# A change to a kernel

A Trainium2 kernel in Tile for eight cores. Each change is traced through the code before it is run; then its result is given, and at the end why.

## The inputs

From the reference program:

~~~python
kernel_name = 'mk_decoder_preln_d1_seqx_r4_ea51df'
~~~

The reference program's inputs, by name, type and shape, before any split over the cores:

~~~text
x: bfloat16 [4, 1024, 256]
ctx_1024: bfloat16 [4, 64, 256]
L0_attn_W_qkv: bfloat16 [256, 768]
L0_attn_b_qkv: bfloat16 [768]
L0_attn_W_out: bfloat16 [256, 256]
L0_attn_b_out: bfloat16 [256]
L0_xattn_Wq: bfloat16 [256, 256]
L0_xattn_bq: bfloat16 [256]
L0_xattn_Wk: bfloat16 [256, 256]
L0_xattn_bk: bfloat16 [256]
L0_xattn_Wv: bfloat16 [256, 256]
L0_xattn_bv: bfloat16 [256]
L0_xattn_Wo: bfloat16 [256, 256]
L0_xattn_bo: bfloat16 [256]
L0_ffn_W_fc: bfloat16 [1024, 256]
L0_ffn_ln_w: bfloat16 [1024]
L0_ffn_ln_b: bfloat16 [1024]
L0_ffn_W_proj: bfloat16 [256, 1024]
~~~

## The kernel

This version passes the check below.

~~~python
import numpy as np
import concourse.bass as bass
from concourse import mybir
F32 = mybir.dt.float32
BF16 = mybir.dt.bfloat16
ACTF = mybir.ActivationFunctionType
ALU = mybir.AluOpType
AXX = mybir.AxisListType.X
P = 128
E = 256
H = 16
D = 16
HID = 1024
LN_EPS = 1e-5
ALL8 = ("core_a", "core_b", "hbm")
def input_shard_spec():
    return {
        "x": (("core_a", "core_b"), "hbm", None),
        "ctx_1024": (("core_a", "core_b"), None, None),
        "L0_ffn_W_fc": (ALL8, None),
        "L0_ffn_W_proj": (None, ALL8),
        "L0_ffn_ln_w": (ALL8,),
        "L0_ffn_ln_b": (ALL8,),
    }
def peer(arm, src_rank, dst_rank):
    from concourse.libnrt import PhysicalAddress, get_dma_mask_from_physical, logical_to_physical_core_id
    base = arm.logical - arm.logical % 8
    src = logical_to_physical_core_id(base + src_rank, arm.node_id_4)
    dst = logical_to_physical_core_id(base + dst_rank, arm.node_id_4)
    pa = PhysicalAddress.from_phys(dst, node_id=arm.node_id_4)
    return pa.pnc, pa.rid, get_dma_mask_from_physical(src, dst)
def kernel(tc, ins, outs):
    from contextlib import ExitStack
    with ExitStack() as st:
        build(tc, ins, outs[0], st)
def build(tc, ins, out, st):
    nc = tc.nc
    V, A, T, G = nc.vector, nc.scalar, nc.tensor, nc.gpsimd
    cpool = st.enter_context(tc.tile_pool(name="const", bufs=1))
    wpool = st.enter_context(tc.tile_pool(name="work", bufs=2))
    ppool = st.enter_context(tc.tile_pool(name="probs", bufs=8))
    psS = st.enter_context(tc.tile_pool(name="psS", bufs=2, space=bass.MemoryType.PSUM))
    psO = st.enter_context(tc.tile_pool(name="psO", bufs=1, space=bass.MemoryType.PSUM))
    psX = st.enter_context(tc.tile_pool(name="psX", bufs=1, space=bass.MemoryType.PSUM))
    psM = st.enter_context(tc.tile_pool(name="psM", bufs=2, space=bass.MemoryType.PSUM))
    def misc(shape, dt=F32):
        return psM.tile(shape, dt, name="misc")
    def bigp(shape):
        return psS.tile(shape, F32, name="S")
    def const(shape, dt, name):
        return cpool.tile(shape, dt, name=name)
    A.preload_act_table_set("natural_log_exp_and_others")
    xv = ins["x"][0].rearrange("(p t) d -> p t d", t=4)
    xt = [const([P, n, E], BF16, f"xt{i}") for i, n in enumerate((1, 1, 2))]
    xs = [xt[0][:, 0, :], xt[1][:, 0, :], xt[2][:, 0, :], xt[2][:, 1, :]]
    hm = np.zeros((P, 136), np.float32)
    hm[:, :128] = np.eye(P)
    for p in range(P):
        hm[p, 128 + p // 16] = 1.0
    import ml_dtypes
    cst_d = nc.inline_tensor(hm.astype(ml_dtypes.bfloat16), name="cst_d")
    cst = const([P, 136], BF16, "cst")
    ident = cst[:, 0:128]
    wq = ins["L0_attn_W_qkv"][:, :].rearrange("(k p) n -> p k n", p=P)
    wqkv = [const([P, 2, E], BF16, f"wqkv{i}") for i in range(3)]
    rows = const([1, 3, E], BF16, "rows")
    nc.sync.dma_start(out=xt[0][:], in_=xv[:, 0:1, :])
    A.dma_start(out=wqkv[0][:], in_=wq[:, :, 0:256])
    nc.sync.dma_start(out=cst[:], in_=cst_d[:, :])
    bqc = const([P, 2], BF16, "bqc")
    A.dma_start(out=bqc[:], in_=ins["L0_attn_b_qkv"][0:256].rearrange("(c p) -> p c", p=P))
    nc.sync.dma_start(out=xt[1][:], in_=xv[:, 1:2, :])
    A.dma_start(out=wqkv[1][:], in_=wq[:, :, 256:512])
    nc.sync.dma_start(out=xt[2][:], in_=xv[:, 2:4, :])
    nc.sync.dma_start(out=wqkv[2][:], in_=wq[:, :, 512:768])
    epsc = const([P, 1], F32, "epsc")
    V.memset(epsc[:], LN_EPS)
    mhalf = const([P, 2], F32, "mhalf")
    V.memset(mhalf[:], -0.5)
    ones_row = const([1, P], BF16, "ones_row")
    V.memset(ones_row[:], 1.0)
    ones_b = const([P, P], BF16, "ones_b")
    V.memset(ones_b[:], 1.0)
    ones_f = const([P, P], F32, "ones_f")
    V.memset(ones_f[:], 1.0)
    scr = const([P, 512], BF16, "scr")
    V.memset(scr[:], 0.0)
    b2row = const([P, E], BF16, "b2row")
    V.memset(b2row[:], 0.0)
    bqf = const([P, 2], F32, "bqf")
    KV = [const([P, 2, 528], BF16, f"KV{g}") for g in range(4)]
    for g in range(2):
        V.memset(KV[g][:, :, 256:528].rearrange("p s (h e) -> p s h e", e=17)[:, :, :, 16:17], 16.0)
    def Kap(t, c):
        return KV[t // 2][:, t % 2, c * P:(c + 1) * P]
    def Vap(t):
        return KV[t // 2][:, t % 2, 256:528].rearrange("p (h e) -> p h e", e=17)
    mask8 = const([P, 8, P], BF16, "mask8")
    xnT = [const([P, 2, P], BF16, f"xnT{u}") for u in range(4)]
    Qm = [const([P, 2, 8, P], BF16, f"Qm{u}") for u in range(4)]
    QT = [const([P, 2, P], BF16, f"QT{u}") for u in range(4)]
    def rstd_pool(var, n):
        ve = wpool.tile([P, n], F32, name="ln_ve")
        V.tensor_scalar(ve[:], var, LN_EPS, None, ALU.add)
        rs = wpool.tile([P, n], F32, name="ln_rs")
        G.tensor_tensor(rs[:], ve[:], mhalf[:, :n], ALU.pow)
        return rs
    def stats(t, mv):
        bs = wpool.tile([P, 6], F32, name="u_bs")
        V.bn_stats(bs[:], xs[t])
        V.bn_aggr(mv, bs[:])
    def rstd_act(mv, n):
        lg = wpool.tile([P, n], F32, name="u_lg")
        A.activation(lg[:], mv, ACTF.Ln, bias=epsc[:])
        rs = wpool.tile([P, n], F32, name="u_rs")
        A.activation(rs[:], lg[:], ACTF.Exp, scale=-0.5)
        return rs
    def unit_norm(t, mean, rs):
        xn = wpool.tile([P, E], BF16, name="u_xn")
        V.tensor_scalar(xn[:], xs[t], mean, rs, ALU.subtract, ALU.mult)
        return xn
    def unit_T(t, xn):
        tp = misc([P, 2, P], BF16)
        for k in range(2):
            T.transpose(tp[:, k, :], xn[:, k * P:(k + 1) * P], ident)
        V.tensor_copy(xnT[t][:], tp[:])
    def unit_q(t, q):
        for c in range(2):
            for k in range(2):
                T.matmul(q[:, c * P:(c + 1) * P], lhsT=wqkv[0][:, k, c * P:(c + 1) * P], rhs=xnT[t][:, k, :],
                         start=(k == 0), stop=(k == 1))
    def unit_k(t, kk):
        for c in range(2):
            for k in range(2):
                T.matmul(kk[:, c * P:(c + 1) * P], lhsT=wqkv[1][:, k, c * P:(c + 1) * P], rhs=xnT[t][:, k, :],
                         start=(k == 0), stop=(k == 1))
    def unit_v(t):
        v = misc([P, E])
        for k in range(2):
            T.matmul(v[:], lhsT=xnT[t][:, k, :], rhs=wqkv[2][:, k, :], start=(k == 0), stop=(k == 1))
        V.tensor_copy(Vap(t)[:, :, 0:16], v[:].rearrange("p (h d) -> p h d", d=16))
    def qmask(u, c, j):
        hs = slice(j * 4, j * 4 + 4)
        V.tensor_tensor(Qm[u][:, c, hs, :], QT[u][:, c, :].unsqueeze(1).to_broadcast([P, 4, P]),
                        mask8[:, hs, :], ALU.mult)
    def load_w(name):
        t = const([P, 2, E], BF16, "w_" + name)
        nc.sync.dma_start(out=t[:], in_=ins[name][:, :].rearrange("(k p) n -> p k n", p=P))
        return t
    fcs = const([P, E], BF16, "fcs")
    nc.sync.dma_start(out=fcs[:], in_=ins["L0_ffn_W_fc"][:, :])
    pjs = const([P, 2, P], BF16, "pjs")
    nc.sync.dma_start(out=pjs[:], in_=ins["L0_ffn_W_proj"][:, :].rearrange("(k p) h -> p k h", p=P))
    wout = load_w("L0_attn_W_out")
    ctxt = const([64, E], BF16, "ctxt")
    nc.sync.dma_start(out=ctxt[:], in_=ins["ctx_1024"][0])
    wk2 = load_w("L0_xattn_Wk")
    wq2 = load_w("L0_xattn_Wq")
    wv2 = load_w("L0_xattn_Wv")
    wo2 = load_w("L0_xattn_Wo")
    cols = const([P, 6], BF16, "cols")
    lnwb = const([P, 2], BF16, "lnwb")
    G.dma_start(out=cols[:, 0:2], in_=ins["L0_attn_b_qkv"][512:768].rearrange("(c p) -> p c", p=P))
    G.dma_start(out=rows[:, 1, :], in_=ins["L0_attn_b_out"][:].unsqueeze(0))
    G.dma_start(out=lnwb[:, 0:1], in_=ins["L0_ffn_ln_w"][:].unsqueeze(1))
    G.dma_start(out=lnwb[:, 1:2], in_=ins["L0_ffn_ln_b"][:].unsqueeze(1))
    def late_loads():
        G.dma_start(out=cols[:, 2:4], in_=ins["L0_xattn_bv"][:].rearrange("(c p) -> p c", p=P))
        G.dma_start(out=cols[:, 4:6], in_=ins["L0_xattn_bq"][:].rearrange("(c p) -> p c", p=P))
        G.dma_start(out=rows[:, 2, :], in_=ins["L0_xattn_bo"][:].unsqueeze(0))
    W = {}
    def transpose_w(src, name):
        dst = const([P, 2, E], BF16, name)
        tp = misc([P, 2, E], BF16)
        for o in range(2):
            for k in range(2):
                T.transpose(tp[:, k, o * P:(o + 1) * P], src[:, o, k * P:(k + 1) * P], ident)
        V.tensor_copy(dst[:], tp[:])
        return dst
    def prep_x():
        lr = const([P, 2, P], BF16, "lr")
        sc = const([P, 2], F32, "bsc")
        V.tensor_scalar(sc[:], cols[:, 0:2], 1.0 / 16.0, None, ALU.mult)
        for k in range(2):
            V.tensor_scalar(lr[:, k, :], ones_b[:], sc[:, k:k + 1], None, ALU.mult)
        yield
        bp = misc([P, E])
        for k in range(2):
            T.matmul(bp[:], lhsT=lr[:, k, :], rhs=wout[:, k, :], start=(k == 0), stop=False)
        T.matmul(bp[:], lhsT=ones_row[:], rhs=rows[:, 1, :], start=False, stop=True)
        b1 = const([P, E], F32, "b1")
        V.tensor_copy(b1[:], bp[:])
        W["b1"] = b1
        yield
        ctxT = const([P, 2, 2, 64], BF16, "ctxT")
        ctp = misc([P, 2, 64], BF16)
        for k in range(2):
            T.transpose(ctp[:, k, :], ctxt[:, k * P:(k + 1) * P], cst[0:64, 0:64])
        V.tensor_copy(ctxT[:], ctp[:].unsqueeze(2).to_broadcast([P, 2, 2, 64]))
        yield
        wkT = transpose_w(wk2, "wkT")
        yield
        K2m = const([P, 2, 8, 64], BF16, "K2m")
        k2 = misc([P, 2, 64])
        for c in range(2):
            for k in range(2):
                T.matmul(k2[:, c, :], lhsT=wkT[:, k, c * P:(c + 1) * P], rhs=ctxT[:, k, 0, :],
                         start=(k == 0), stop=(k == 1))
        k2s = const([P, 2, 64], BF16, "k2s")
        V.tensor_copy(k2s[:], k2[:])
        for c in range(2):
            V.tensor_tensor(K2m[:, c], k2s[:, c, :].unsqueeze(1).to_broadcast([P, 8, 64]),
                            mask8[:, :, 0:64], ALU.mult)
            yield
        W["A"] = const([P, 2, 2, 512], BF16, "A2")
        for c in range(2):
            for k in range(2):
                ap = misc([P, 512])
                T.matmul(ap[:], lhsT=wq2[:, c, k * P:(k + 1) * P], rhs=K2m[:, c].rearrange("p h m -> p (h m)"),
                         start=True, stop=True)
                V.tensor_copy(W["A"][:, k, c, :], ap[:])
                yield
        W["Aok"] = 1
        cb = misc([P, 8])
        for pr in range(8):
            c, g = pr // 4, pr % 4
            T.matmul(cb[:, pr:pr + 1], lhsT=K2m[:, c, 2 * g:2 * g + 2, :], rhs=cols[:, 4 + c:5 + c],
                     start=True, stop=True)
        cbs = const([P, 8], F32, "cbs")
        V.tensor_copy(cbs[:], cb[:])
        yield
        wvT = transpose_w(wv2, "wvT")
        yield
        ecb = const([P, 8], F32, "ecb")
        A.activation(ecb[:], cbs[:], ACTF.Exp, scale=0.25)
        yield
        v2 = misc([P, E])
        for k in range(2):
            T.matmul(v2[:], lhsT=ctxT[:, k, :, :], rhs=wvT[:, k, :], start=(k == 0), stop=(k == 1))
        v2v = v2[:].rearrange("p (pr two d) -> p pr two d", two=2, d=16)
        for i in range(2):
            hs = slice(64 * i, 64 * i + 64)
            V.tensor_tensor(V2x[hs, :, i, 0:16], v2v[hs, :, i, :],
                            ecb[hs].unsqueeze(2).to_broadcast([64, 8, 16]), ALU.mult)
            V.tensor_copy(V2x[hs, :, i, 16:17], ecb[hs].unsqueeze(2))
        yield
        W["woT"] = transpose_w(wo2, "woT")
        yield
        bp = misc([1, E])
        for k in range(2):
            T.matmul(bp[:], lhsT=cols[:, 2 + k:3 + k], rhs=W["woT"][:, k, :], start=(k == 0), stop=False)
        T.matmul(bp[:], lhsT=ones_row[0:1, 0:1], rhs=rows[:, 2, :], start=False, stop=True)
        V.tensor_copy(b2row[0:1, :], bp[:])
        W["b2"] = b2row
        yield
    V2x = const([P, 8, 2, 17], BF16, "V2x")
    xb = const([P, 4, E], BF16, "xb")
    asum = const([P, 2], F32, "asum")
    gall = const([P, 8, 2], F32, "gall")
    wsh = const([P, 770], BF16, "wsh")
    wts = const([P, 8, 770], BF16, "wts")
    lnwf = const([P, 2], F32, "lnwf")
    def prep_pool():
        G.memset(V2x[:], 0.0)
        G.memset(wsh[:, 512:513], 1.0)
        G.memset(wsh[:, 513:514], -1.0)
        G.tensor_copy(lnwf[:], lnwb[:])
        yield
        while "b1" not in W:
            yield
        for t in range(4):
            G.tensor_tensor(xb[:, t, :], xs[t], W["b1"][:], ALU.add)
            yield
        W["xb"] = 1
    def prep_f(cc):
        V.tensor_reduce(asum[:, 0:1], fcs[:], AXX, ALU.add, apply_absolute_value=True)
        V.tensor_reduce(asum[:, 1:2], pjs[:].rearrange("p a b -> p (a b)"), AXX, ALU.add, apply_absolute_value=True)
        cc.remote_dma_broadcast_einops(gall[:].rearrange("p r w -> p r w"), asum[:], remote_sem=cc.sems[2],
                                       repeat="R p f -> S p R f")
        cc.wait_inc(cc.sems[2], 16, acquire=[gall[:]])
        for _ in range(14):
            yield
        gsum = const([P, 2], F32, "gsum")
        V.tensor_reduce(gsum[:], gall[:].rearrange("p r w -> p w r"), AXX, ALU.add)
        yield
        gm = misc([P, 2])
        T.matmul(gm[:], lhsT=ones_f[:], rhs=gsum[:], start=True, stop=True)
        thr = const([P, 2, 2], F32, "thr")
        V.tensor_scalar(thr[:, :, 0], gm[:], 1.0 / (HID * E), 1e-6, ALU.mult, ALU.add)
        V.tensor_scalar(thr[:, :, 1], thr[:, :, 0], -0.5, None, ALU.mult)
        V.tensor_scalar(thr[:, :, 0], thr[:, :, 0], 0.5, None, ALU.mult)
        yield
        tern = []
        for wi, w in enumerate((fcs[:], pjs[:].rearrange("p a b -> p (a b)"))):
            ta = const([P, E], BF16, f"ta{wi}")
            tb = const([P, E], BF16, f"tb{wi}")
            V.tensor_scalar(ta[:], w, thr[:, wi, 1:2], 1.0, ALU.is_ge, ALU.subtract)
            V.tensor_scalar(tb[:], w, thr[:, wi, 0:1], None, ALU.is_gt)
            V.tensor_tensor(tb[:], tb[:], ta[:], ALU.add)
            tern.append(tb)
            yield
        yield
        tp = misc([P, 2, 2, P], BF16)
        for wi in range(2):
            for k in range(2):
                T.transpose(tp[:, wi, k, :], tern[wi][:, k * P:(k + 1) * P], ident)
        V.tensor_copy(wsh[:, 0:256], tp[:, 0])
        wp0 = const([P, E], BF16, "wp0")
        V.tensor_copy(wp0[:], tp[:, 1])
        yield
        G.tensor_scalar(wsh[:, 256:512], wp0[:], lnwf[:, 0:1], None, ALU.mult)
        G.tensor_scalar(wsh[:, 514:770], wp0[:], lnwf[:, 1:2], None, ALU.mult)
        cc.remote_dma_broadcast_einops(wts[:], wsh[:], remote_sem=cc.sems[3], repeat="R p f -> S p R f")
        cc.wait_inc(cc.sems[3], 16, acquire=[wts[:]])
        for _ in range(24):
            yield
        for nm, o in (("cs", 256), ("c0", 514)):
            cs = misc([P, E])
            for t in range(8):
                T.matmul(cs[:], lhsT=ones_b[:], rhs=wts[:, t, o:o + 256], start=(t == 0), stop=(t == 7))
                if t % 2 == 1:
                    yield
            W[nm] = const([P, E], F32, nm + "f")
            V.tensor_copy(W[nm][:], cs[:])
            yield
    def normalise(O):
        Ov = O[:, 0:272].rearrange("p (h e) -> p h e", e=17)
        r = wpool.tile([P, H], F32, name="rl")
        V.reciprocal(r[:], Ov[:, :, 16])
        ao = wpool.tile([P, E], BF16, name="ao")
        V.tensor_tensor(ao[:].rearrange("p (h d) -> p h d", d=16), Ov[:, :, 0:16],
                        r[:].unsqueeze(2).to_broadcast([P, H, D]), ALU.mult)
        return ao
    def evac(dst, src, tail):
        if tail:
            A.activation(dst, src, ACTF.Copy)
        else:
            V.tensor_copy(dst, src)
    def transpose_act(src, name, tail):
        tp = misc([P, 2, P], BF16)
        for k in range(2):
            T.transpose(tp[:, k, :], src[:, k * P:(k + 1) * P], ident)
        dst = wpool.tile([P, 2, P], BF16, name=name)
        evac(dst[:], tp[:], tail)
        return dst
    def ln_stats(src):
        bs = wpool.tile([P, 6], F32, name="c_bs")
        mv = wpool.tile([P, 2], F32, name="c_mv")
        V.bn_stats(bs[:], src)
        V.bn_aggr(mv[:], bs[:])
        return mv, rstd_pool(mv[:, 1:2], 1)
    def ln_norm(src, mv, rs):
        xn = wpool.tile([P, E], BF16, name="c_xn")
        V.tensor_scalar(xn[:], src, mv[:, 0:1], rs[:], ALU.subtract, ALU.mult)
        return xn
    xn3T = [const([P, 2, P], BF16, f"xn3T{b}") for b in range(4)]
    x2c = [const([P, E], F32, f"x2c{b}") for b in range(4)]
    yout = [const([P, E], BF16, f"yout{b}") for b in range(4)]
    def chain(b, O):
        ao = normalise(O)
        yield
        aoT = transpose_act(ao, "aoT", False)
        while "xb" not in W:
            yield
        yield
        X = psX.tile([P, E], F32, name="X")
        T.matmul(X[:], lhsT=ident, rhs=xb[:, b, :], start=True, stop=False, skip_group_check=True)
        for k in range(2):
            T.matmul(X[:], lhsT=aoT[:, k, :], rhs=wout[:, k, :], start=False, stop=(k == 1), skip_group_check=True)
        mv, rs = ln_stats(X[:])
        yield
        xn = ln_norm(X[:], mv, rs)
        yield
        yield
        xn2T = transpose_act(xn, "xn2T", False)
        while "Aok" not in W or "b2" not in W:
            yield
        yield
        W["x", b] = (xn2T, X)
        while ("O2", b) not in W:
            yield
        ao2 = normalise(W["O2", b])
        yield
        ao2T = transpose_act(ao2, "ao2T", False)
        yield
        for k in range(2):
            T.matmul(X[:], lhsT=ao2T[:, k, :], rhs=W["woT"][:, k, :], start=False, stop=(k == 1),
                     skip_group_check=True)
        mv, rs = ln_stats(X[:])
        yield
        xn3 = ln_norm(X[:], mv, rs)
        V.tensor_copy(x2c[b][:], X[:])
        yield
        yield
        tp = misc([P, 2, P], BF16)
        for k in range(2):
            T.transpose(tp[:, k, :], xn3[:, k * P:(k + 1) * P], ident)
        V.tensor_copy(xn3T[b][:], tp[:])
        yield
    def add_c0(b):
        G.tensor_tensor(x2c[b][:], x2c[b][:], W["c0"][:], ALU.add)
    def tail_chain():
        b = 3
        hidden(0)
        gelu(0)
        ao = normalise(Ob[b])
        aoT = transpose_act(ao, "aoT", False)
        hidden(1, range(0, 4))
        X = psX.tile([P, E], F32, name="X")
        T.matmul(X[:], lhsT=ident, rhs=xb[:, b, :], start=True, stop=False, skip_group_check=True)
        for k in range(2):
            T.matmul(X[:], lhsT=aoT[:, k, :], rhs=wout[:, k, :], start=False, stop=(k == 1), skip_group_check=True)
        mv, rs = ln_stats(X[:])
        hidden(1, range(4, 8))
        gelu(1)
        y_stat(0)
        y_main(0, range(0, 4))
        xn = ln_norm(X[:], mv, rs)
        xn2T = transpose_act(xn, "xn2T", False)
        W["x", b] = (xn2T, X)
        sm0, rs0 = y_rs(0)
        y_main(0, range(4, 8))
        x_S(b, 0)
        pt0 = x_exp(b, 0)
        x_S(b, 1)
        pt1 = x_exp(b, 1)
        y_fin(0, y_mid(0, sm0), rs0)
        send([0], 4)
        y_stat(1)
        x_PV(b, 0, pt0)
        x_PV(b, 1, pt1)
        hidden(2)
        gelu(2)
        ao2 = normalise(W["O2", b])
        ao2T = transpose_act(ao2, "ao2T", False)
        sm1, rs1 = y_rs(1)
        for k in range(2):
            T.matmul(X[:], lhsT=ao2T[:, k, :], rhs=W["woT"][:, k, :], start=False, stop=(k == 1),
                     skip_group_check=True)
        mv, rs = ln_stats(X[:])
        y_main(1)
        y_stat(2)
        xn3 = ln_norm(X[:], mv, rs)
        tp = misc([P, 2, P], BF16)
        for k in range(2):
            T.transpose(tp[:, k, :], xn3[:, k * P:(k + 1) * P], ident)
        V.tensor_copy(xn3T[b][:], tp[:])
        y_fin(1, y_mid(1, sm1), rs1)
        send([1], 5)
        hidden(3, range(0, 4))
        hidden(3, range(4, 8))
        gelu(3)
        sm2, rs2 = y_rs(2)
        y_main(2)
        V.tensor_tensor(x2c[b][:], X[:], W["c0"][:], ALU.add)
        y_fin(2, y_mid(2, sm2), rs2)
        send([2], 6)
        y_stat(3)
        y_main(3)
        sm3, rs3 = y_rs(3)
        y_fin(3, y_mid(3, sm3), rs3)
        send([3], 7)
    def x_S(b, hf):
        xn2T, X = W["x", b]
        S = bigp([P, 4, P])
        for j in range(4):
            for k in range(2):
                T.matmul(S[:, j, :], lhsT=W["A"][:, k, hf, j * P:(j + 1) * P], rhs=xn2T[:, k, :],
                         start=(k == 0), stop=(k == 1))
        if hf == 1:
            T.matmul(X[:], lhsT=ones_b[:], rhs=W["b2"][:], start=False, stop=False, skip_group_check=True)
        Stile["x", b, hf] = S
    def x_exp(b, hf):
        pt = wpool.tile([P, 4, P], BF16, name="pt2")
        A.activation(pt[:], Stile.pop(("x", b, hf))[:], ACTF.Exp, scale=0.25)
        return pt
    def x_PV(b, hf, pt):
        if hf == 0:
            W["O2t", b] = misc([P, 512])
        O2 = W["O2t", b]
        for j in range(4):
            pr = hf * 4 + j
            T.matmul(O2[:, pr * 34:(pr + 1) * 34], lhsT=pt[:, j, :], rhs=V2x[:, pr, :, :],
                     start=(pr == 0), stop=True, skip_group_check=True)
        if hf == 1:
            W["O2", b] = O2
    Gt, yS, yP, yM = {}, {}, {}, {}
    def hidden(b, ts=range(8)):
        if (b, ts[0] // 4) not in yS:
            yS[b, ts[0] // 4] = S = bigp([P, 8, P])
            if len(ts) == 8 or ts[0] == 0 and b == 1:
                yS[b, 1] = S
        S = yS[b, ts[0] // 4]
        for t in ts:
            for k in range(2):
                T.matmul(S[:, t, :], lhsT=wts[:, t, k * P:(k + 1) * P], rhs=xn3T[b][:, k, :],
                         start=(k == 0), stop=(k == 1))
    def gelu(b):
        g = Gt[b] = const([P, 8, P], BF16, f"G{b}")
        for hf in range(2):
            hs = slice(hf * 4, hf * 4 + 4)
            A.activation(g[:, hs, :], yS[b, hf][:, hs, :], ACTF.Gelu)
    def y_stat(b):
        y = yP[b] = misc([P, 130])
        g = Gt[b]
        for t in range(8):
            T.matmul(y[:, 0:128], lhsT=g[:, t, :], rhs=g[:, t, :], start=(t == 0), stop=(t == 7),
                     skip_group_check=True)
            T.matmul(y[:, 128:130], lhsT=g[:, t, :], rhs=wts[:, t, 512:514], start=False, stop=(t == 7),
                     skip_group_check=True)
    def y_main(b, ts=range(8)):
        if b not in yM:
            yM[b] = psO.tile([P, 512], F32, name="O")
        g = Gt[b]
        for t in ts:
            T.matmul(yM[b][:, 0:256], lhsT=g[:, t, :], rhs=wts[:, t, 256:512], start=(t == 0), stop=(t == 7),
                     skip_group_check=True)
    def y_rs(b):
        y = yP[b]
        dg = wpool.tile([P, P], F32, name="dg")
        sm = wpool.tile([P, 3], F32, name="sm")
        V.tensor_scalar(sm[:, 0:2], y[:, 128:130], 1.0 / HID, None, ALU.mult)
        V.scalar_tensor_tensor(dg[:], y[:, 0:128], 1.0 / HID, ident, ALU.mult, ALU.mult, accum_out=sm[:, 2:3])
        var = wpool.tile([P, 1], F32, name="var")
        V.scalar_tensor_tensor(var[:], sm[:, 0:1], sm[:, 1:2], sm[:, 2:3], ALU.mult, ALU.add)
        return sm, rstd_pool(var[:], 1)
    def y_mid(b, sm):
        tt = wpool.tile([P, E], F32, name="tt")
        V.scalar_tensor_tensor(tt[:], W["cs"][:], sm[:, 1:2], yM[b][:, 0:256], ALU.mult, ALU.add)
        return tt
    def y_fin(b, tt, rs):
        V.scalar_tensor_tensor(yout[b][:], tt[:], rs[:], x2c[b][:], ALU.mult, ALU.add)
    every = [const([P, 7, E], BF16, f"every{b}") for b in range(4)]
    ov = out[:, :, :].flatten_outer_dims().rearrange("(r p t) d -> p r t d", r=8, t=4)
    def send(blocks, sem):
        cc = W["cc"]
        for arm in tc.SwitchCoreId([mybir.EngineType.Pool, mybir.EngineType.SP], n=128):
            r = arm.logical % 8
            if r == 0:
                for b in blocks:
                    nc.sync.dma_start(out=ov[:, 0, b, :], in_=yout[b][:])
                n = len(blocks) * sum(bin(peer(arm, s, 0)[2]).count("1") for s in range(1, 8))
                cc.wait_inc(cc.sems[sem], n, acquire=[every[b][:] for b in blocks])
                for b in blocks:
                    nc.sync.dma_start(out=ov[:, 1:8, b, :], in_=every[b][:])
            else:
                pid, rid, mask = peer(arm, r, 0)
                for b in blocks:
                    cc.remote_dma(every[b][:, r - 1, :], yout[b][:], remote_sem=cc.sems[sem],
                                  pid=pid, routing_id=rid, dma_engine_mask=mask)
    tiles = [(b, kb, c) for b in range(4) for kb in range(8) for c in range(2)]
    Stile = {}
    Ob = {}
    def emit_S(i):
        b, kb, c = tiles[i]
        S = bigp([P, 2, 512])
        for g in range(2):
            T.matmul(S[:, g, :], lhsT=Kap(kb, c),
                     rhs=Qm[b][:, c, 4 * g:4 * g + 4].rearrange("p h q -> p (h q)"), start=True, stop=True)
        Stile[i] = S
    def emit_exp(i):
        pt = ppool.tile([P, 8, P], BF16, name="pt")
        A.activation(pt[:].rearrange("p h q -> p (h q)"), Stile.pop(i)[:].rearrange("p g n -> p (g n)"), ACTF.Exp)
        return pt
    def emit_PV(i, pt):
        b, kb, c = tiles[i]
        if b not in Ob:
            Ob[b] = psO.tile([P, 512], F32, name="O")
        first, last = i % 16 == 0, i % 16 >= 14
        for j in range(8):
            h = c * 8 + j
            T.matmul(Ob[b][:, h * 17:h * 17 + 17], lhsT=pt[:, j, :], rhs=Vap(kb)[:, h, :],
                     start=(first and j == 0), stop=last, skip_group_check=True)
    def step(g):
        try:
            next(g)
            return True
        except StopIteration:
            return False
    class Lane:
        def __init__(self):
            self.q = []
        def add(self, g):
            self.q.append(g)
        def pump(self, n):
            while self.q and n > 0:
                if step(self.q[0]):
                    n -= 1
                else:
                    self.q.pop(0)
        def run(self):
            while self.q:
                self.pump(1)
    def qmasks(u):
        for c in range(2):
            for j in range(2):
                qmask(u, c, j)
                yield
    def qpart(t):
        q = misc([P, E])
        unit_q(t, q)
        for c in range(2):
            V.tensor_scalar(QT[t][:, c, :], q[:, c * P:(c + 1) * P], bqf[:, c:c + 1], None, ALU.add)
    def kpart(t):
        kk = misc([P, E])
        unit_k(t, kk)
        V.tensor_copy(KV[t // 2][:, t % 2, 0:256], kk[:])
    def startup():
        wu = bigp([P, 2, 512])
        for i in range(7):
            T.matmul(wu[:, i % 2, :], lhsT=scr[:, 0:128], rhs=scr[:], start=True, stop=True)
        G.tensor_copy(mask8[:], cst[:, 128:136].unsqueeze(2).to_broadcast([P, 8, P]))
        mv = const([P, 4, 2], F32, "mv")
        stats(0, mv[:, 0, :])
        rs0 = rstd_act(mv[:, 0, 1:2], 1)
        V.tensor_copy(bqf[:], bqc[:])
        xn0 = unit_norm(0, mv[:, 0, 0:1], rs0[:])
        stats(1, mv[:, 1, :])
        rs1 = rstd_act(mv[:, 1, 1:2], 1)
        unit_T(0, xn0)
        q = misc([P, E])
        unit_q(0, q)
        for c in range(2):
            A.activation(QT[0][:, c, :], q[:, c * P:(c + 1) * P], ACTF.Identity, bias=bqf[:, c:c + 1])
        kk = misc([P, E])
        unit_k(0, kk)
        stats(2, mv[:, 2, :])
        stats(3, mv[:, 3, :])
        A.activation(KV[0][:, 0, 0:256], kk[:], ACTF.Copy)
        rs = rstd_act(mv[:, 2:4, 1], 2)
        qmask(0, 0, 0)
        qmask(0, 0, 1)
        xn1 = unit_norm(1, mv[:, 1, 0:1], rs1[:])
        emit_S(0)
        qmask(0, 1, 0)
        qmask(0, 1, 1)
        unit_T(1, xn1)
        kk = misc([P, E])
        unit_k(1, kk)
        emit_S(1)
        xn2 = unit_norm(2, mv[:, 2, 0:1], rs[:, 0:1])
        V.tensor_copy(KV[0][:, 1, 0:256], kk[:])
        xn3 = unit_norm(3, mv[:, 3, 0:1], rs[:, 1:2])
        unit_T(2, xn2)
        return xn3
    def units(cc, xn3):
        unit_v(0)
        kpart(2)
        yield
        unit_T(3, xn3)
        unit_v(1)
        pair_send(cc, 0)
        yield
        kpart(3)
        yield
        unit_v(2)
        yield
        unit_v(3)
        pair_send(cc, 1)
        late_loads()
        yield
        for t in (1, 2, 3):
            qpart(t)
            yield
    def pair_send(cc, g):
        for arm in tc.SwitchCoreId([ENG.Pool], n=128):
            r = arm.logical % 8
            pid, rid, mask = peer(arm, r, r ^ 1)
            cc.remote_dma(KV[2 + g][:].rearrange("p s n -> p (s n)"), KV[g][:].rearrange("p s n -> p (s n)"),
                          remote_sem=cc.sems[g], pid=pid, routing_id=rid, dma_engine_mask=mask)
            cc.wait_inc(cc.sems[g], bin(peer(arm, r ^ 1, r)[2]).count("1"), acquire=[KV[2 + g][:]])
    ENG = mybir.EngineType
    shared = [KV[2], KV[3], gall, wts] + every
    with tc.collective(replica_groups=[list(range(8))], shared_outs=[e[:] for e in shared], sems=8) as cc:
        with tc.manual_schedule(engines={ENG.PE, ENG.Activation, ENG.DVE, ENG.Pool}):
            la, lb, lp = Lane(), Lane(), Lane()
            la.add(units(cc, startup()))
            la.add(qmasks(1))
            lp.add(prep_pool())
            pf = prep_f(cc)
            lb.add(prep_x())
            stream = []
            for i in range(64):
                stream.append(("t", i))
                if i >= 16 and i % 16 in (8, 9):
                    stream.append(("x", i // 16 - 1, i % 16 - 8))
            def j_S(job):
                if job[0] == "t":
                    emit_S(job[1])
                else:
                    while ("x", job[1]) not in W:
                        for l in (la, lb, lp):
                            l.pump(1)
                    x_S(job[1], job[2])
            def j_PV(prev):
                if prev is None:
                    return
                job, pt = prev
                if job[0] == "x":
                    x_PV(job[1], job[2], pt)
                    return
                i = job[1]
                emit_PV(i, pt)
                if i % 16 == 15 and i < 63:
                    la.run()
                    la.add(chain(i // 16, Ob[i // 16]))
            prev = None
            W["cc"] = cc
            for n, job in enumerate(stream):
                i = job[1]
                is_t = job[0] == "t"
                pt = emit_exp(i) if is_t else x_exp(i, job[2])
                if n + 2 < len(stream):
                    j_S(stream[n + 2])
                j_PV(prev)
                prev = (job, pt)
                if not is_t:
                    continue
                la.pump(1)
                if i >= 8:
                    lb.pump(1)
                if i >= 9:
                    step(pf)
                if i >= 6:
                    lp.pump(1)
                if i in (26, 42):
                    qm = qmasks(2 + (i - 26) // 16)
                if 26 <= i < 31 or 42 <= i < 47:
                    step(qm)
            for l in (la, lb, lp):
                l.run()
            while step(pf):
                pass
            j_PV(prev)
            for b in range(3):
                add_c0(b)
            tail_chain()
~~~

## The check

Each version is built for the chip and then run in the instruction-level simulator with its race detector on. The run must end, and the outputs must be finite and agree with the reference within bounds. A version can fail by a data race, a semaphore race, a deadlock, NaN or inf, wrong values, a read of memory that it has not written, or a refusal by the build. The simulator fills memory that was never written with NaN and refuses most reads of bytes that still belong to an earlier tile. Tile gives a tile its slot at its first write; tiles of one tag take their slots in the order in which the code first writes them, while other ready work may be reordered; a deadlock over slots is found when the kernel is built.

## Change 1, to the kernel above

~~~diff
--- before.py
+++ after.py
@@ -183,7 +183,7 @@
         V.tensor_scalar(sc[:], cols[:, 0:2], 1.0 / 16.0, None, ALU.mult)
         for k in range(2):
             V.tensor_scalar(lr[:, k, :], ones_b[:], sc[:, k:k + 1], None, ALU.mult)
-        yield
+        yield 0, .5, 2
         bp = misc([P, E])
         for k in range(2):
             T.matmul(bp[:], lhsT=lr[:, k, :], rhs=wout[:, k, :], start=(k == 0), stop=False)
@@ -191,15 +191,15 @@
         b1 = const([P, E], F32, "b1")
         V.tensor_copy(b1[:], bp[:])
         W["b1"] = b1
-        yield
+        yield .4, .33, 1
         ctxT = const([P, 2, 2, 64], BF16, "ctxT")
         ctp = misc([P, 2, 64], BF16)
         for k in range(2):
             T.transpose(ctp[:, k, :], ctxt[:, k * P:(k + 1) * P], cst[0:64, 0:64])
         V.tensor_copy(ctxT[:], ctp[:].unsqueeze(2).to_broadcast([P, 2, 2, 64]))
-        yield
+        yield .25, .2, 1
         wkT = transpose_w(wk2, "wkT")
-        yield
+        yield .26, .33, 1
         K2m = const([P, 2, 8, 64], BF16, "K2m")
         k2 = misc([P, 2, 64])
         for c in range(2):
@@ -208,10 +208,11 @@
                          start=(k == 0), stop=(k == 1))
         k2s = const([P, 2, 64], BF16, "k2s")
         V.tensor_copy(k2s[:], k2[:])
+        yield .16, .15, 1
         for c in range(2):
             V.tensor_tensor(K2m[:, c], k2s[:, c, :].unsqueeze(1).to_broadcast([P, 8, 64]),
                             mask8[:, :, 0:64], ALU.mult)
-            yield
+            yield 0, .34, 1
         W["A"] = const([P, 2, 2, 512], BF16, "A2")
         for c in range(2):
             for k in range(2):
@@ -219,7 +220,7 @@
                 T.matmul(ap[:], lhsT=wq2[:, c, k * P:(k + 1) * P], rhs=K2m[:, c].rearrange("p h m -> p (h m)"),
                          start=True, stop=True)
                 V.tensor_copy(W["A"][:, k, c, :], ap[:])
-                yield
+                yield .26, .6, 1
         W["Aok"] = 1
         cb = misc([P, 8])
         for pr in range(8):
@@ -228,12 +229,12 @@
                      start=True, stop=True)
         cbs = const([P, 8], F32, "cbs")
         V.tensor_copy(cbs[:], cb[:])
-        yield
+        yield .3, .07, 1
         wvT = transpose_w(wv2, "wvT")
-        yield
+        yield .26, .33, 1
         ecb = const([P, 8], F32, "ecb")
         A.activation(ecb[:], cbs[:], ACTF.Exp, scale=0.25)
-        yield
+        yield 0, 0, 1
         v2 = misc([P, E])
         for k in range(2):
             T.matmul(v2[:], lhsT=ctxT[:, k, :, :], rhs=wvT[:, k, :], start=(k == 0), stop=(k == 1))
@@ -243,16 +244,17 @@
             V.tensor_tensor(V2x[hs, :, i, 0:16], v2v[hs, :, i, :],
                             ecb[hs].unsqueeze(2).to_broadcast([64, 8, 16]), ALU.mult)
             V.tensor_copy(V2x[hs, :, i, 16:17], ecb[hs].unsqueeze(2))
-        yield
+        W["V2ok"] = 1
+        yield .26, .7, 1
         W["woT"] = transpose_w(wo2, "woT")
-        yield
+        yield .26, .33, 1
         bp = misc([1, E])
         for k in range(2):
             T.matmul(bp[:], lhsT=cols[:, 2 + k:3 + k], rhs=W["woT"][:, k, :], start=(k == 0), stop=False)
         T.matmul(bp[:], lhsT=ones_row[0:1, 0:1], rhs=rows[:, 2, :], start=False, stop=True)
         V.tensor_copy(b2row[0:1, :], bp[:])
         W["b2"] = b2row
-        yield
+        yield .35, .33, 1
     V2x = const([P, 8, 2, 17], BF16, "V2x")
     xb = const([P, 4, E], BF16, "xb")
     asum = const([P, 2], F32, "asum")
@@ -265,12 +267,12 @@
         G.memset(wsh[:, 512:513], 1.0)
         G.memset(wsh[:, 513:514], -1.0)
         G.tensor_copy(lnwf[:], lnwb[:])
-        yield
+        yield 0, 0, 1
         while "b1" not in W:
-            yield
+            yield 0, 0, 1
         for t in range(4):
             G.tensor_tensor(xb[:, t, :], xs[t], W["b1"][:], ALU.add)
-            yield
+            yield 0, 0, 1
         W["xb"] = 1
     def prep_f(cc):
         V.tensor_reduce(asum[:, 0:1], fcs[:], AXX, ALU.add, apply_absolute_value=True)
@@ -278,18 +280,17 @@
         cc.remote_dma_broadcast_einops(gall[:].rearrange("p r w -> p r w"), asum[:], remote_sem=cc.sems[2],
                                        repeat="R p f -> S p R f")
         cc.wait_inc(cc.sems[2], 16, acquire=[gall[:]])
-        for _ in range(14):
-            yield
+        yield 0, .7, 14
         gsum = const([P, 2], F32, "gsum")
         V.tensor_reduce(gsum[:], gall[:].rearrange("p r w -> p w r"), AXX, ALU.add)
-        yield
+        yield 0, .1, 1
         gm = misc([P, 2])
         T.matmul(gm[:], lhsT=ones_f[:], rhs=gsum[:], start=True, stop=True)
         thr = const([P, 2, 2], F32, "thr")
         V.tensor_scalar(thr[:, :, 0], gm[:], 1.0 / (HID * E), 1e-6, ALU.mult, ALU.add)
         V.tensor_scalar(thr[:, :, 1], thr[:, :, 0], -0.5, None, ALU.mult)
         V.tensor_scalar(thr[:, :, 0], thr[:, :, 0], 0.5, None, ALU.mult)
-        yield
+        yield .1, .4, 1
         tern = []
         for wi, w in enumerate((fcs[:], pjs[:].rearrange("p a b -> p (a b)"))):
             ta = const([P, E], BF16, f"ta{wi}")
@@ -298,8 +299,7 @@
             V.tensor_scalar(tb[:], w, thr[:, wi, 0:1], None, ALU.is_gt)
             V.tensor_tensor(tb[:], tb[:], ta[:], ALU.add)
             tern.append(tb)
-            yield
-        yield
+            yield 0, .6, 2
         tp = misc([P, 2, 2, P], BF16)
         for wi in range(2):
             for k in range(2):
@@ -307,22 +307,21 @@
         V.tensor_copy(wsh[:, 0:256], tp[:, 0])
         wp0 = const([P, E], BF16, "wp0")
         V.tensor_copy(wp0[:], tp[:, 1])
-        yield
+        yield .26, .4, 1
         G.tensor_scalar(wsh[:, 256:512], wp0[:], lnwf[:, 0:1], None, ALU.mult)
         G.tensor_scalar(wsh[:, 514:770], wp0[:], lnwf[:, 1:2], None, ALU.mult)
         cc.remote_dma_broadcast_einops(wts[:], wsh[:], remote_sem=cc.sems[3], repeat="R p f -> S p R f")
         cc.wait_inc(cc.sems[3], 16, acquire=[wts[:]])
-        for _ in range(24):
-            yield
+        yield 0, 0, 16
         for nm, o in (("cs", 256), ("c0", 514)):
             cs = misc([P, E])
             for t in range(8):
                 T.matmul(cs[:], lhsT=ones_b[:], rhs=wts[:, t, o:o + 256], start=(t == 0), stop=(t == 7))
-                if t % 2 == 1:
-                    yield
+                if t < 7:
+                    yield .13, 0, 1
             W[nm] = const([P, E], F32, nm + "f")
             V.tensor_copy(W[nm][:], cs[:])
-            yield
+            yield .13, .33, 1
     def normalise(O):
         Ov = O[:, 0:272].rearrange("p (h e) -> p h e", e=17)
         r = wpool.tile([P, H], F32, name="rl")
@@ -356,47 +355,61 @@
     xn3T = [const([P, 2, P], BF16, f"xn3T{b}") for b in range(4)]
     x2c = [const([P, E], F32, f"x2c{b}") for b in range(4)]
     yout = [const([P, E], BF16, f"yout{b}") for b in range(4)]
-    def chain(b, O):
-        ao = normalise(O)
-        yield
+    def chain(b):
+        ao = normalise(Ob[b])
+        yield 0, .6, 1
         aoT = transpose_act(ao, "aoT", False)
-        while "xb" not in W:
-            yield
-        yield
+        yield .13, .2, 1
+        while "xb" not in W or W.get("Xdone", 0) < b:
+            yield 0, 0, 1
         X = psX.tile([P, E], F32, name="X")
         T.matmul(X[:], lhsT=ident, rhs=xb[:, b, :], start=True, stop=False, skip_group_check=True)
         for k in range(2):
             T.matmul(X[:], lhsT=aoT[:, k, :], rhs=wout[:, k, :], start=False, stop=(k == 1), skip_group_check=True)
         mv, rs = ln_stats(X[:])
-        yield
+        yield .4, .5, 1
         xn = ln_norm(X[:], mv, rs)
-        yield
-        yield
+        yield 0, .45, 2
         xn2T = transpose_act(xn, "xn2T", False)
-        while "Aok" not in W or "b2" not in W:
-            yield
-        yield
-        W["x", b] = (xn2T, X)
-        while ("O2", b) not in W:
-            yield
+        yield .13, .2, 1
+        while "Aok" not in W:
+            yield 0, 0, 1
+        pts = []
+        for hf in range(2):
+            x_S(b, hf, xn2T, range(0, 2))
+            yield .26, 0, 1
+            x_S(b, hf, xn2T, range(2, 4))
+            yield .26, 0, 1
+            pts.append(x_exp(b, hf))
+            yield -.25, 0, hf
+        while "V2ok" not in W:
+            yield 0, 0, 1
+        for hf in range(2):
+            x_PV(b, hf, pts[hf])
+        yield .2, 0, 1
         ao2 = normalise(W["O2", b])
-        yield
+        yield 0, .6, 1
         ao2T = transpose_act(ao2, "ao2T", False)
-        yield
+        yield .13, .2, 1
+        while "b2" not in W:
+            yield 0, 0, 1
+        x_proj(X, ao2T)
+        mv, rs = ln_stats(X[:])
+        yield .4, .5, 1
+        xn3 = ln_norm(X[:], mv, rs)
+        V.tensor_copy(x2c[b][:], X[:])
+        W["Xdone"] = b + 1
+        yield 0, .8, 2
+        tp = misc([P, 2, P], BF16)
+        for k in range(2):
+            T.transpose(tp[:, k, :], xn3[:, k * P:(k + 1) * P], ident)
+        V.tensor_copy(xn3T[b][:], tp[:])
+        yield .13, .2, 1
+    def x_proj(X, ao2T):
+        T.matmul(X[:], lhsT=ones_b[:], rhs=W["b2"][:], start=False, stop=False, skip_group_check=True)
         for k in range(2):
             T.matmul(X[:], lhsT=ao2T[:, k, :], rhs=W["woT"][:, k, :], start=False, stop=(k == 1),
                      skip_group_check=True)
-        mv, rs = ln_stats(X[:])
-        yield
-        xn3 = ln_norm(X[:], mv, rs)
-        V.tensor_copy(x2c[b][:], X[:])
-        yield
-        yield
-        tp = misc([P, 2, P], BF16)
-        for k in range(2):
-            T.transpose(tp[:, k, :], xn3[:, k * P:(k + 1) * P], ident)
-        V.tensor_copy(xn3T[b][:], tp[:])
-        yield
     def add_c0(b):
         G.tensor_tensor(x2c[b][:], x2c[b][:], W["c0"][:], ALU.add)
     def tail_chain():
@@ -417,12 +430,11 @@
         y_main(0, range(0, 4))
         xn = ln_norm(X[:], mv, rs)
         xn2T = transpose_act(xn, "xn2T", False)
-        W["x", b] = (xn2T, X)
         sm0, rs0 = y_rs(0)
         y_main(0, range(4, 8))
-        x_S(b, 0)
+        x_S(b, 0, xn2T)
         pt0 = x_exp(b, 0)
-        x_S(b, 1)
+        x_S(b, 1, xn2T)
         pt1 = x_exp(b, 1)
         y_fin(0, y_mid(0, sm0), rs0)
         send([0], 4)
@@ -434,24 +446,24 @@
         ao2 = normalise(W["O2", b])
         ao2T = transpose_act(ao2, "ao2T", False)
         sm1, rs1 = y_rs(1)
-        for k in range(2):
-            T.matmul(X[:], lhsT=ao2T[:, k, :], rhs=W["woT"][:, k, :], start=False, stop=(k == 1),
-                     skip_group_check=True)
+        x_proj(X, ao2T)
         mv, rs = ln_stats(X[:])
         y_main(1)
         y_stat(2)
+        tt1 = y_mid(1, sm1)
+        y_main(2, range(0, 4))
         xn3 = ln_norm(X[:], mv, rs)
         tp = misc([P, 2, P], BF16)
         for k in range(2):
             T.transpose(tp[:, k, :], xn3[:, k * P:(k + 1) * P], ident)
         V.tensor_copy(xn3T[b][:], tp[:])
-        y_fin(1, y_mid(1, sm1), rs1)
+        y_main(2, range(4, 8))
+        y_fin(1, tt1, rs1)
         send([1], 5)
         hidden(3, range(0, 4))
         hidden(3, range(4, 8))
         gelu(3)
         sm2, rs2 = y_rs(2)
-        y_main(2)
         V.tensor_tensor(x2c[b][:], X[:], W["c0"][:], ALU.add)
         y_fin(2, y_mid(2, sm2), rs2)
         send([2], 6)
@@ -460,16 +472,14 @@
         sm3, rs3 = y_rs(3)
         y_fin(3, y_mid(3, sm3), rs3)
         send([3], 7)
-    def x_S(b, hf):
-        xn2T, X = W["x", b]
-        S = bigp([P, 4, P])
-        for j in range(4):
+    def x_S(b, hf, xn2T, js=range(4)):
+        if js[0] == 0:
+            Stile["x", b, hf] = misc([P, 4, P])
+        S = Stile["x", b, hf]
+        for j in js:
             for k in range(2):
                 T.matmul(S[:, j, :], lhsT=W["A"][:, k, hf, j * P:(j + 1) * P], rhs=xn2T[:, k, :],
                          start=(k == 0), stop=(k == 1))
-        if hf == 1:
-            T.matmul(X[:], lhsT=ones_b[:], rhs=W["b2"][:], start=False, stop=False, skip_group_check=True)
-        Stile["x", b, hf] = S
     def x_exp(b, hf):
         pt = wpool.tile([P, 4, P], BF16, name="pt2")
         A.activation(pt[:], Stile.pop(("x", b, hf))[:], ACTF.Exp, scale=0.25)
@@ -571,31 +581,41 @@
             h = c * 8 + j
             T.matmul(Ob[b][:, h * 17:h * 17 + 17], lhsT=pt[:, j, :], rhs=Vap(kb)[:, h, :],
                      start=(first and j == 0), stop=last, skip_group_check=True)
-    def step(g):
-        try:
-            next(g)
-            return True
-        except StopIteration:
-            return False
     class Lane:
+        def __init__(self, gen, start=0, force=False):
+            self.gen, self.ready, self.force, self.live = gen, start, force, True
+        def step(self):
+            try:
+                c = next(self.gen)
+                return c
+            except StopIteration:
+                self.live = False
+                return None
+    class Side:
         def __init__(self):
-            self.q = []
-        def add(self, g):
-            self.q.append(g)
-        def pump(self, n):
-            while self.q and n > 0:
-                if step(self.q[0]):
-                    n -= 1
-                else:
-                    self.q.pop(0)
-        def run(self):
-            while self.q:
-                self.pump(1)
+            self.lanes, self.pe, self.dve = [], 0.5, 1.0
+        def pump(self, i):
+            self.pe = min(self.pe + 0.18, 0.30)
+            self.dve = min(self.dve + 0.85, 1.0)
+            for l in self.lanes:
+                while l.live and l.ready <= i and (l.force or (self.pe > 0 and self.dve > 0)):
+                    c = l.step()
+                    if c is not None:
+                        self.pe -= c[0]
+                        self.dve -= c[1]
+                        l.ready = i + c[2]
+            self.lanes = [l for l in self.lanes if l.live]
+        def drain(self):
+            while self.lanes:
+                for l in self.lanes:
+                    if l.step() is None:
+                        break
+                self.lanes = [l for l in self.lanes if l.live]
     def qmasks(u):
         for c in range(2):
             for j in range(2):
                 qmask(u, c, j)
-                yield
+                yield 0, .34, 1
     def qpart(t):
         q = misc([P, E])
         unit_q(t, q)
@@ -646,22 +666,23 @@
     def units(cc, xn3):
         unit_v(0)
         kpart(2)
-        yield
+        yield .52, .66, 1
         unit_T(3, xn3)
         unit_v(1)
         pair_send(cc, 0)
-        yield
+        yield .4, .5, 1
         kpart(3)
-        yield
+        yield .26, .33, 1
         unit_v(2)
-        yield
+        yield .26, .33, 1
         unit_v(3)
         pair_send(cc, 1)
         late_loads()
-        yield
-        for t in (1, 2, 3):
-            qpart(t)
-            yield
+        yield .26, .33, 1
+    def qlane(u):
+        qpart(u)
+        yield .26, .5, 1
+        yield from qmasks(u)
     def pair_send(cc, g):
         for arm in tc.SwitchCoreId([ENG.Pool], n=128):
             r = arm.logical % 8
@@ -673,65 +694,34 @@
     shared = [KV[2], KV[3], gall, wts] + every
     with tc.collective(replica_groups=[list(range(8))], shared_outs=[e[:] for e in shared], sems=8) as cc:
         with tc.manual_schedule(engines={ENG.PE, ENG.Activation, ENG.DVE, ENG.Pool}):
-            la, lb, lp = Lane(), Lane(), Lane()
-            la.add(units(cc, startup()))
-            la.add(qmasks(1))
-            lp.add(prep_pool())
-            pf = prep_f(cc)
-            lb.add(prep_x())
-            stream = []
-            for i in range(64):
-                stream.append(("t", i))
-                if i >= 16 and i % 16 in (8, 9):
-                    stream.append(("x", i // 16 - 1, i % 16 - 8))
-            def j_S(job):
-                if job[0] == "t":
-                    emit_S(job[1])
-                else:
-                    while ("x", job[1]) not in W:
-                        for l in (la, lb, lp):
-                            l.pump(1)
-                    x_S(job[1], job[2])
-            def j_PV(prev):
-                if prev is None:
-                    return
-                job, pt = prev
-                if job[0] == "x":
-                    x_PV(job[1], job[2], pt)
-                    return
-                i = job[1]
+            side = Side()
+            W["cc"] = cc
+            un = Lane(units(cc, startup()), 0, True)
+            side.lanes = [un, Lane(prep_pool(), 6, True), Lane(qlane(1), 5, True), Lane(qlane(2), 20),
+                          Lane(qlane(3), 36), Lane(prep_x(), 6)]
+            pf = Lane(prep_f(cc), 9)
+            side.lanes.append(pf)
+            pvq = []
+            def pv():
+                i, pt = pvq.pop(0)
                 emit_PV(i, pt)
                 if i % 16 == 15 and i < 63:
-                    la.run()
-                    la.add(chain(i // 16, Ob[i // 16]))
-            prev = None
-            W["cc"] = cc
-            for n, job in enumerate(stream):
-                i = job[1]
-                is_t = job[0] == "t"
-                pt = emit_exp(i) if is_t else x_exp(i, job[2])
-                if n + 2 < len(stream):
-                    j_S(stream[n + 2])
-                j_PV(prev)
-                prev = (job, pt)
-                if not is_t:
-                    continue
-                la.pump(1)
-                if i >= 8:
-                    lb.pump(1)
-                if i >= 9:
-                    step(pf)
-                if i >= 6:
-                    lp.pump(1)
-                if i in (26, 42):
-                    qm = qmasks(2 + (i - 26) // 16)
-                if 26 <= i < 31 or 42 <= i < 47:
-                    step(qm)
-            for l in (la, lb, lp):
-                l.run()
-            while step(pf):
-                pass
-            j_PV(prev)
+                    l = Lane(chain(i // 16), i + 3)
+                    side.dve -= l.step()[1]
+                    side.lanes.insert(len(side.lanes) - (pf.live and i < 40), l)
+            for i in range(64):
+                pvq.append((i, emit_exp(i)))
+                if i + 2 < 64:
+                    emit_S(i + 2)
+                if i % 16 == 0 and i > 0:
+                    pv()
+                elif i % 16 >= 2 or i < 16 and i > 0:
+                    for _ in range(2 if len(pvq) > 2 else 1):
+                        pv()
+                side.pump(i)
+            while pvq:
+                pv()
+            side.drain()
             for b in range(3):
                 add_c0(b)
             tail_chain()
~~~

### Trace

1. The diff in order.
 - `prep_x`, `prep_pool`, `prep_f` and `units` yield cost tuples. `prep_x` gains a yield after `k2s` and sets `W["V2ok"]`. The `cs` loops in `prep_f` yield after each of t = 0..6, with `cs` (tag misc) open.
 - `chain(b)` reads `Ob[b]`, gates X on `Xdone`, and runs `x_S`, `x_exp` and `x_PV` itself.
 - `x_proj` takes over the b2 matmul.
 - `tail_chain` moves `y_mid(1, ...)` and `y_main(2)` earlier.
 - `x_S` moves from tag S (psS) to misc (psM, 2 slots), written in two halves.
 - `Lane`/`Side` pump on pe/dve budgets; `qlane(u)` builds Q and masks; the main loop uses `pvq`.

2. Banks: psS holds 2 x 4 KiB = 4 banks, psO 1, psX 1, psM 2, a total of 8. The new `misc([P, 4, P])` is 4·128·4 = 2048 B, exactly one bank.

3. Main loop. At i=0 no PV runs. From i=1 to 15, PV(i-1) runs. At i=16, `pv()` takes 15, and `chain(0)`'s first step emits `normalise(Ob[0])`. At i=17 none runs; at i=18 the queue is [16,17,18] and two run. Is the single O slot rewritten before its read? PV(16) comes after the normalise in emission order, so the slot's release is ahead. At i=63 the queue keeps 63, which `while pvq` emits. At most 3 of the 8 probs slots are live.

4. Do K and V exist at first use? `un` is forced: pump 0 gives V0 and K2, pump 1 V1, pump 2 K3, pump 3 V2, pump 4 V3. `emit_S(4)` at i=2 needs K2, `emit_S(6)` at i=4 needs K3, PV(4) at i=5 needs V2 and PV(6) at i=7 needs V3. Each is already written. `qlane(1)` is forced from 5, with masks at 6 to 9; `emit_S(16)` comes at i=14.

5. Could `emit_S(32)` at i=30 read an unwritten `Qm[2]`, since `qlane(2)` is not forced? The budgets, run by hand:
 - The forced lanes leave pe at -0.04 at i=9. At 10, `prep_x` and `prep_f` take their first steps (`prep_f` then ready at 24).
 - b1 is emitted at 12, ctxT at 13, wkT at 14, k2s at 16, K2m at 17 and 18. `xb` finishes at 17. `chain(0)` transposes at 18 and writes X at 19, leaving pe -0.36.
 - At 21 pe is about 0; rounding decides whether qpart runs at 21 or 22. Either way pe is 0.10 at 23.
 - Masks follow at 23, 24, 26 and 27. All of `Qm[2]` precedes i=30.

6. Continuing:
 - `Aok` is set by 27, wvT comes at 29, V2ok at 31, woT at 32 and b2 at 33.
 - `qlane(3)`: qpart at 36, masks at 37, 39, 40, 41. `emit_S(48)` at i=46 finds `Qm[3]` written.
 - `chain(0)`: xn2T at 35, scores at 37 and 39, exp at 40 followed at once by half of the second score tile, its rest at 41, exp at 42 or 43, PV at 44, normalise at 45, projection at 47, `Xdone` = 1 at 48.
 - `chain(1)` writes X at 49, after `chain(0)`'s last read of the single psX slot.

7. Three live misc tiles would make PE wait for a slot whose release needs a later PE instruction. Does that occur?
 - While score tile hf0 is open (37 to 40) only masks run beside it.
 - While hf1 is open (40 to 42 or 43), `chain(1)`'s `transpose_act` adds one tile: two live. `prep_f`'s `gm` at 42 or 43 comes after the exp that closes hf1.
 - O2 is open 44 to 45; `prep_f` then emits only ternary work on DVE.
 - `prep_f` transposes at 51 and broadcasts at 52 with `yield 0, 0, 16`, so it is ready at 68: `cs` cannot open inside the loop.

8. The drain has lanes `chain(1)`, `prep_f`, `chain(2)`. Round 1: `chain(1)` sets `Xdone` = 2, `prep_f` opens `cs`, `chain(2)` writes X. Round 2: `chain(1)`'s transpose and `cs`, two live; it then ends. Afterwards only `prep_f` and `chain(2)` remain, each holding at most one misc tile between steps: `cs` beside xn2T, scores, O2, ao2T or the xn3 transpose. The first `cs` closes at t=7 while score hf1 is open, then the second opens: two again. No third tile forms.

9. Tail misc count: yP0 with the xn2T transpose; `y_rs(0)` closes yP0 before `x_S(b, 0, xn2T)`; each score closes at its exp; yP1 with O2; `normalise` closes O2 before ao2T; yP2 with the xn3 transpose. Never three.

10. Can `y_main(2, range(0, 4))` block on psO's one slot? `tt1 = y_mid(1, sm1)` is emitted before it and is the last reader of yM[1]; it needs sm1, from the earlier `y_rs(1)`. Gt[2] exists from `gelu(2)`. The split keeps t=0 start and t=7 stop in the same tile, with the transposes in another bank.

11. Accumulation: X starts once per chain, then `x_proj` adds b2 and two products with start=False in X's own bank, whose bits nothing clears. As the Trainium skill's PSUM page puts it, a `first_mm` clears only its own bank's bits, not data. The score groups each finish before the next start, so the yield between j=1 and j=2 costs nothing; O2 starts once at pr=0 and fills disjoint columns.

12. Work tags with two slots: ao from `chain(1)` lives 32 to 40, `chain(0)`'s ao2 45 to 46, `chain(2)`'s ao 48 to 52. aoT of `chain(1)` lives 40 to 49, that of `chain(2)` 52 to the drain. The two pt2 tiles of `chain(0)` are consumed at 44, before `chain(1)`'s first at 57. None exceeds two.

13. Pool order is alike on all cores: pair sends at pumps 1 and 4, asum broadcast at 10, weights broadcast at 52. Each core sends before its wait, so no cycle forms; semaphores and counts are untouched. `V2x` and `wsh` memsets at 6 precede their writers, and wts arrive before `cs` reads them.

14. The riskiest accesses are the unforced `Qm[2]` read at i=30, closed by masks finishing at 27, and misc occupancy, closed by the 16-step delay that pushes `cs` into the drain. No fault is found; the forecast is a pass.

Verdict before the run: it passes the check (chance of passing: 85 in 100).

### Result

The version passed the check.

## Why change 1 passed

A near version deadlocked:

~~~text
concourse.bass_interp.DeadlockException: Deadlock detected!
Tile O_1427 (needed by I-1428, InstMatmult from kernel.py::581) is waiting for a slot of tag 'O' (without tag= or offset=, a tile's tag is its name) of pool 'psO' (bufs=1); all of that tag's slots are held by O_1133.
If the tiles on a line above must be live at the same time, raise bufs= for their tag or give some of them another tag.
Core 0, ins I-1429, InstMatmult from kernel.py::581 deadlocked waiting for instruction I-1428, InstMatmult from kernel.py::581 to start in instruction I-1429
[cut]
~~~

From that version to this one:

~~~diff
--- before.py
+++ after.py
@@ -361,5 +361,5 @@
         aoT = transpose_act(ao, "aoT", False)
         yield .13, .2, 1
-        while "xb" not in W:
+        while "xb" not in W or W.get("Xdone", 0) < b:
             yield 0, 0, 1
         X = psX.tile([P, E], F32, name="X")
@@ -399,4 +399,5 @@
         xn3 = ln_norm(X[:], mv, rs)
         V.tensor_copy(x2c[b][:], X[:])
+        W["Xdone"] = b + 1
         yield 0, .8, 2
         tp = misc([P, 2, P], BF16)
@@ -706,5 +707,7 @@
                 emit_PV(i, pt)
                 if i % 16 == 15 and i < 63:
-                    side.lanes.insert(len(side.lanes) - (pf.live and i < 40), Lane(chain(i // 16)))
+                    l = Lane(chain(i // 16), i + 3)
+                    side.dve -= l.step()[1]
+                    side.lanes.insert(len(side.lanes) - (pf.live and i < 40), l)
             for i in range(64):
                 pvq.append((i, emit_exp(i)))
~~~

The weak place is psO, a pool with `bufs=1`: the first `emit_PV` of a block takes the slot that `normalise(Ob[b])` of the block before must still read. Under `manual_schedule` the code's order is each listed engine's order.

`side.dve -= l.step()[1]` keeps it right: the chain's first step, the normalise, is emitted right after PV 15, 31 or 47, whatever the budget. The next block's first PV is emitted two trips later.

The near version inserts `Lane(chain(i // 16))` unstepped, so `pump` decides. Recounted, pe after the earlier lanes is -0.05 at i=16 but 0.13 at 17, so block 0 is normalised in time. At 32 and 33 the `woT` and `b2` steps leave -0.14 and -0.31, and PV(32) is emitted at 34. At 35 `chain(0)` emits its xn2T transpose and copy first and leaves -0.08.

So DVE holds a copy that needs a PE transpose queued behind the stuck matmul, and the normalise comes later still. That fits "O_1427 ... is waiting for a slot of tag 'O'", held by O_1133: likely `Ob[2]` and `Ob[1]`. The message gives the slot rule; the order comes from the code.

On a chip. No chip run of this version is shown, and a pass in the simulator leaves that open.

The trace in hindsight. Step 3 decided it: "`chain(0)`'s first step emits `normalise(Ob[0])`" before PV(16). It ran only the first block boundary by hand; the near version's own trouble, recounted, falls at i=34, and the same unconditional step covers it. Step 6 closes the X slot: `Xdone` is set at 48 and `chain(1)` writes X at 49. The pe recounts that matter (-0.36 at 19, 0.10 at 23, b2 at 33, transposes at 18, 35 and 40) agree with the code. Step 14 ranked `Qm[2]` and the misc slots as riskiest and left out the O slot. The pass settles the doubts on misc occupancy and unforced masks for the checker.

To carry over. When budgeted lanes decide emission order under a manual schedule, check at every block boundary that the last reader of a one-slot tile is emitted before the tile's next first write, whatever the budget holds.
